# A change to a kernel

A Trainium2 kernel in raw Bass. Each change is traced through the code before it is run; then its result is given, and at the end why.

## The inputs

The reference program's inputs, by name, type and shape:

~~~text
L0_attn_a_x: float32 [8, 512, 128]
L0_attn_a_time_maa_x: float32 [128]
L0_attn_a_time_maa_w: float32 [128]
L0_attn_a_time_maa_k: float32 [128]
L0_attn_a_time_maa_v: float32 [128]
L0_attn_a_time_maa_r: float32 [128]
L0_attn_a_time_maa_g: float32 [128]
L0_attn_a_time_maa_w1: float32 [128, 160]
L0_attn_a_time_maa_w2: float32 [5, 32, 128]
L0_attn_a_time_decay: float32 [128]
L0_attn_a_time_decay_w1: float32 [128, 64]
L0_attn_a_time_decay_w2: float32 [64, 128]
L0_attn_a_time_faaaa: float32 [16, 8]
L0_attn_a_W_r: float32 [128, 128]
L0_attn_a_W_k: float32 [128, 128]
L0_attn_a_W_v: float32 [128, 128]
L0_attn_a_W_g: float32 [128, 128]
L0_attn_a_W_o: float32 [128, 128]
L0_attn_a_ln_gamma: float32 [128]
L0_attn_a_ln_beta: float32 [128]
L0_attn_b_Wq: float32 [128, 128]
L0_attn_b_Wk: float32 [128, 128]
L0_attn_b_Wv: float32 [128, 128]
L0_attn_b_Wo: float32 [128, 128]
L0_attn_b_Wqp: float32 [128, 128]
L0_attn_b_Wkp: float32 [128, 128]
L0_attn_b_lambda_raw: float32 [16]
L0_ffn_router_w: float32 [8, 128]
L0_ffn_w1: float32 [8, 256, 128]
L0_ffn_w2: float32 [8, 128, 256]
~~~

## The kernel

This version passes the check below. Parts that the changes do not touch are left out, as marked.

~~~python
from contextlib import ExitStack
import numpy as np
import concourse.bass as bass
from concourse import mybir
ALU = mybir.AluOpType
ACT = mybir.ActivationFunctionType
F32 = mybir.dt.float32
F32R = mybir.dt.float32r
BF16 = mybir.dt.bfloat16
AX_X = mybir.AxisListType.X
P = 128
NB = 8
# ... lines 13 to 18 left out
NE = 8
# ... lines 20 to 23 left out
HC = 2
# ... lines 25 to 124 left out
        self.engine, self.order, self.start, self.each, self.n = engine, order, call * each, each, 0
# ... lines 126 to 177 left out
def rwkv_phase(nc, rows, loads, following, rest):
# ... lines 179 to 185 left out
    with ExitStack() as ctx:
# ... lines 187 to 190 left out
        def sem(name):
            return ctx.enter_context(nc.semaphore(f"rwkv_{name}"))
# ... lines 193 to 200 left out
        xT = sb("xT", [P, T + 1])
# ... lines 202 to 232 left out
        ps_t = ps_p[1]
        prepared = sem("prepared")
        turned = sem("turned")
        xT_ready = sem("xT_ready")
# ... lines 237 to 266 left out
        def _(pe):
            mm = nc.tensor.matmul
            def turn(b, first):
# ... lines 270 to 272 left out
                for t in range(TC):
                    last = nc.tensor.transpose(ps_t[:, t * P:(t + 1) * P], norm.xn[:, t * P:(t + 1) * P], ident[:])
                last.then_inc(turned, 1)
            def product(b, s, n, first, start, width, moving):
# ... lines 277 to 283 left out
                mm(out[0:width, :], w[0:moving.shape[0], start:start + width], moving, start=True,
# ... lines 285 to 289 left out
            def term(b, s, f, first):
# ... lines 291 to 296 left out
                mm(ps_m[(f + s) % 2][:], w[rows, W_LORA2 + f * P:W_LORA2 + (f + 1) * P], src[rows, :],
# ... lines 298 to 314 left out
            def spread_v(b, s, n, first):
# ... lines 316 to 322 left out
                mm(ps_v[n % 2][:], takes, v_high[rows, s, :], start=True, stop=False)
                mm(ps_v[n % 2][:], takes, v_low[rows, s, :], start=False, stop=True).then_inc(vj_done, 1)
            def sum_k(b, half, first):
# ... lines 326 to 328 left out
                for q in range(4):
                    last = mm(ps_y[32 * q:32 * q + 32, :], sel[:, 32 * half:32 * half + 32],
                              rs[:, 4 * half + q, :], start=(half == 0), stop=False)
                last.then_inc(sum_done, 1)
            def add_bonus(b):
                pe.wait_ge(y_order, b * STEPS + BONUS)
                for q in range(4):
                    last = mm(ps_y[32 * q:32 * q + 32, :], ident[:, 32 * q:32 * q + 32], bonus[:], start=False, stop=True)
                last.then_inc(sum_done, 1)
            def sum_ruk(b):
                pe.wait_ge(ruk_ready, b + 1)
                pe.wait_ge(added, b + 1)
                mm(ps_s[:], sel[:, SUM_HEAD:SUM_HEAD + P], ruk[:], start=True, stop=True).then_inc(s_done, 1)
            def centre(b):
                pe.wait_ge(y_copied, b + 1)
                mm(ps_y[:], sel[:, CENTRE:CENTRE + P], y[:], start=True, stop=True).then_inc(s_done, 1)
            def variance(b):
                pe.wait_ge(square_ready, b + 1)
                mm(ps_s[:], sel[:, MEAN_HEAD:MEAN_HEAD + P], square[:], start=True, stop=True).then_inc(s_done, 1)
            def output(b):
                pe.wait_ge(y_order, b * STEPS + GATED)
                for t in range(TC):
                    last = mm(ps_s[:, t * P:(t + 1) * P], z[:, t * P:(t + 1) * P], w[:, W_O:W_O + P],
# ... lines 352 to 402 left out
        def _(act):
# ... lines 404 to 409 left out
            def front(b, s, slot, first=False):
                p = lambda n: ps_p[n % 2]
                if slot == 0:
# ... lines 413 to 415 left out
                    fn(xT[:, 1:T + 1], ps_t[:], ACT.Copy).then_inc(xT_ready, 1)
# ... lines 417 to 483 left out
        def _(pool):
            tt = nc.gpsimd.tensor_tensor
            def front(b, s, slot, first=False):
                if 2 <= slot < 7:
# ... lines 488 to 492 left out
                    tt(xf[:, (f + s) % 2, :], mixed[:, (f + s) % 2, :], xT[:, 1:T + 1], ALU.add).then_inc(xf_ready, 1)
# ... lines 494 to 520 left out
        def _(v):
            tt, ts, stt = nc.vector.tensor_tensor, nc.vector.tensor_scalar, nc.vector.scalar_tensor_tensor
            nc.vector.memset(xT[:, 0:1], 0.0)
# ... lines 524 to 528 left out
            def front(b, s, slot, first=False):
                p = lambda n: ps_p[n % 2]
                if slot == 0:
                    v.wait_ge(xT_ready, b + 1)
                    tt(xx[:], xT[:, 0:T], ps_t[:], ALU.subtract).then_inc(xx_ready, 1)
                    v.wait_ge(xx_ready, b * 2 + 1)
                    stt(xxx[:], xx[:], col[:, MAA_X:MAA_X + 1], xT[:, 1:T + 1], ALU.mult, ALU.add).then_inc(xx_ready, 1)
# ... lines 536 to 608 left out
def attention_stage(nc, x, ident, minus_half, started, loads, norm, following, soft_flat, value_flat, parts_flat, again,
# ... lines 610 to 617 left out
    FULL = 7 * T
# ... lines 619 to 641 left out
    with ExitStack() as ctx:
# ... lines 643 to 646 left out
        def sem(name):
            return ctx.enter_context(nc.semaphore(f"attn_{name}"))
# ... lines 649 to 675 left out
        xT = [flat_probs[:, 2 * FULL + s * T:2 * FULL + (s + 1) * T] for s in range(2)]
        ps_p, ps_q = ps("ps_p", [P, 2, T]), ps("ps_q", [P, 2, T])
        ps_t, ps_v = ps("ps_t", [P, T]), ps("ps_v", [P, T])
        ps_o, ps_f = ps("ps_o", [P, T]), ps("ps_f", [P, T])
        ps_g, ps_h = [ps_p[:, 0, :], ps_p[:, 1, :], ps_t[:]], [ps_q[:, 0, :], ps_q[:, 1, :], ps_v[:]]
        prepared, zeroed, filled = sem("prepared"), sem("zeroed"), sem("filled")
        LAMBDA_READY, COLUMNS_READY, CAST = 1, 2, 3
        turned, xT_ready = sem("turned"), sem("xT_ready")
# ... lines 684 to 801 left out
        def _(pe):
            mm = nc.tensor.matmul
# ... lines 804 to 806 left out
            def turn(n):
                pe.wait_ge(norm.normed, n + 1)
                if n >= 1:
                    pe.wait_ge(xT_ready, n)
                for t in range(TC):
                    last = nc.tensor.transpose(ps_t[:, t * P:(t + 1) * P], norm.xn[:, t * P:(t + 1) * P], ident[:])
                last.then_inc(turned, 1)
            def phases(n):
                pe.wait_ge(xT_ready, n + 1)
                if n >= 1:
                    pe.wait_ge(tanh_done, n)
                for s, at in enumerate((W_QP, W_KP)):
                    last = mm(ps_p[:, s, :], w[:, at:at + P], xT[n % 2], start=True, stop=True)
                last.then_inc(phase_done, 1)
            def queries_and_keys(n):
                if n >= 1:
                    pe.wait_ge(q_copied, n)
                for s, at in enumerate((W_Q, W_K)):
                    last = mm(ps_q[:, s, :], w[:, at:at + P], xT[n % 2], start=True, stop=True)
                last.then_inc(qk_done, 1)
            def values(n):
                if n >= 1:
                    pe.wait_ge(v_copied, n)
                for t in range(TC):
                    last = mm(ps_v[:, t * P:(t + 1) * P], xT[n % 2][:, t * P:(t + 1) * P], w[:, W_V:W_V + P],
                              start=True, stop=True)
                last.then_inc(v_done, 1)
            def mean(name, b):
# ... lines 835 to 837 left out
                mm(ps_f[:], mean_head[:], soft[:, s, :], start=True, stop=True).then_inc(f_done, 1)
            def scores_for_maximum(u, m):
# ... lines 840 to 849 left out
                def score(m, i, **flags):
                    t, h, _ = MAXIMA[m]
                    return mm(tiles(m)[:, i, :], stack[0][q][0:ROWS, h + i, t * P:(t + 1) * P],
                              stack[1][q][0:ROWS, h + i, 0:(t + 1) * P], **flags)
                def close(m, i):
                    t = MAXIMA[m][0]
                    return mm(tiles(m)[:, i, t * P:(t + 1) * P], ident_b[:], mask[:], start=False, stop=True)
                if part == 0:
                    free(m)
                    mm(tiles(m), ident_b[:], mask[:].unsqueeze(1).broadcast_to([P, 4, P]), start=True, stop=False)
# ... lines 860 to 885 left out
            def scores(b, q, k):
# ... lines 887 to 890 left out
                def tile(at, h, j):
                    width = T - j * P
                    return mm(ps_h[n % 3][:, at:at + width], stack[1][q][:, h, j * P:(j + 1) * P],
# ... lines 894 to 906 left out
            def weigh_values(b, g, j):
# ... lines 908 to 913 left out
                for hh in range(4):
                    last = mm(ps_o[32 * hh:32 * hh + 32, j * P:T], v_ones[:, b % 2, j, 4 * g + hh, :],
# ... lines 916 to 930 left out
            def project(b):
                use("FW", b)
                for t in range(TC):
                    last = mm(ps_f[:, t * P:(t + 1) * P], oT[:, t * P:(t + 1) * P], w[:, W_O:W_O + P],
# ... lines 935 to 1002 left out
        def _(act):
            fn = nc.scalar.activation
            def turned_copy(n):
# ... lines 1006 to 1008 left out
                fn(xT[n % 2], ps_t[:], ACT.Copy).then_inc(xT_ready, 1)
# ... lines 1010 to 1091 left out
            def round_weights(n):
                _, w1_cols, w2_cols = again.tiles
                w1_high, _, w2_high, _ = split
# ... lines 1095 to 1098 left out
                if n < 4:
                    cols = slice(n * T, (n + 1) * T)
                    fn(w1_high[:, cols], w1_cols[:, cols], ACT.Copy).then_inc(high_ready[0], 1)
# ... lines 1102 to 1279 left out
        def _(v):
# ... lines 1281 to 1329 left out
            def split_weights(n):
                _, w1_cols, w2_cols = again.tiles
                w1_high, w1_low, w2_high, w2_low = split
                v.wait_ge(high_ready[0], 3 * NB + n + 1)
                if n < 4:
                    cols = slice(n * T, (n + 1) * T)
                    last = tt(w1_low[:, cols], w1_cols[:, cols], w1_high[:, cols].bitcast(F32), ALU.subtract)
# ... lines 1337 to 1454 left out
                scale_circle(1, s, 2)
            for k in range(-8, 0):
                features(2, k)
            for b in range(NB):
                for q in range(2):
                    for k in SLOTS:
                        u = b * 2 + q + 1
                        if u < 2 * NB:
                            take(u, maxima_at(k))
                        between(b, q, k)
            normalise("E1", LAST)
            add_output(LAST)
def moe_phase(nc, phase, rows, loads, norm, ready=None, following=None, output=None):
    x, ident, minus_half, codes, started = rows.x, rows.ident, rows.minus_half, rows.codes, rows.started
    HT = HC * T
    GATE_STEPS = 16
    EARLY = 4
    PIECES = 4
    PIECE = NE * HC * P // PIECES
    WEIGHED_AT = {3: [0], 4: [1, 2], 5: [3, 4]}
    WHEN = {
        1: dict(stats=(0, 0), scale=(0, 0), turn=(0, 1), copies=(0, 1), route=(0, 2), gates=[(0, 2 + n) for n in range(5)],
                fold=(0, 7)),
        2: dict(stats=(0, 1), scale=(0, 2), turn=(0, 3), copies=(0, 4), route=(1, 0), gates=[(1, n) for n in range(5)],
                fold=(1, 5)),
        3: dict(stats=(1, 0), scale=(1, 1), turn=(1, 2), copies=(1, 3), route=(1, 6),
                gates=[(1, 6), (1, 7), (2, 0), (2, 1), (2, 2)], fold=(2, 3)),
    }
    for later in range(4, NB):
        c = later - 2
        WHEN[later] = dict(stats=(c, 0), scale=(c, 1), turn=(c, 2), copies=(c, 3), route=(c, 4),
                           gates=[(c, 5), (c, 6), (c, 7), (c + 1, 0), (c + 1, 1)], fold=(c + 1, 2))
    OUT_SLOT, ADD_SLOT = 5, 6
    def due(stage, b, e):
        return [c for c in WHEN if WHEN[c][stage] == (b, e)]
    def gates_due(b, e):
        return [(c, n) for c in WHEN for n, place in enumerate(WHEN[c]["gates"]) if place == (b, e)]
    def sums_through(g):
        return g // NE * (NE - 1) + g % NE
    with ExitStack() as ctx:
        def sb(name, shape, dt=F32):
            return ctx.enter_context(nc.sbuf_tensor(f"{phase}_{name}", shape, dt))
        def ps(name, shape=(P, 512), dt=F32):
            return ctx.enter_context(nc.psum_tensor(f"{phase}_{name}", list(shape), dt))
        def sem(name):
            return ctx.enter_context(nc.semaphore(f"{phase}_{name}"))
        scratch = [nc.dram_tensor(f"{phase}_gates{s}", (NE * TC, P), F32, kind="Internal").ap() for s in range(2)]
        router, w1_cols, w2_cols = loads.tiles
        if ready is None:
            w1_high, w1_low = (sb(name, [P, NE * HC * P], F32R)[:] for name in ("w1_high", "w1_low"))
            w2_high, w2_low = (sb(name, [P, NE * C], F32R)[:] for name in ("w2_high", "w2_low"))
        else:
            w1_high, w1_low, w2_high, w2_low = ready
        xT = sb("xT", [P, T])
        x_high = sb("x_high", [P, 3, T], F32R)
        x_low = sb("x_low", [P, 3, T], F32R)
        logits = sb("logits", [P, TC, NE])
        code = sb("code", [P, TC, NE])
        first = sb("first", [P, TC, NE])
        second = sb("second", [P, TC, NE])
        rest = sb("rest", [P, TC, NE])
        top = sb("top", [P, 4, TC])
        gap = sb("gap_of_two", [P, TC])
        tanh_gap = sb("tanh_gap", [P, TC])
        share = sb("share", [P, 2, TC])
        gate = sb("gate", [P, NE, TC])
        gate_rows = sb("gate_rows", [NE * TC, P])
        gate_all = sb("gate_all", [P, 2, NE, T])
        hidden = sb("hidden", [P, 2, HT])
        hidden_high = sb("hidden_high", [P, 2, T], F32R)
        hidden_low = sb("hidden_low", [P, 2, T], F32R)
        early_y = sb("early_y", [P, EARLY, T])
        gated = sb("gated", [P, 3, T])
        total = sb("total", [P, 2, T])
        ps_t = ps("ps_t")
        ps_r = ps("ps_r")
        ps_h = [[ps(f"ps_h{s}{k}") for k in range(HC)] for s in range(2)]
        ps_y = [ps(f"ps_y{s}") for s in range(2)]
        if ready is None:
            rounded, split = sem("rounded"), sem("split")
# ... lines 1535 to 1541 stand in the diff
        gate_turned = sem("gate_turned")
        gate_rows_ready = sem("gate_rows_ready")
        gate_kept = sem("gate_kept")
        gate_landed = [[sem(f"gate_landed{s}{half}") for half in range(2)] for s in range(2)]
        up_done = sem("up_done")
        gelu_done = sem("gelu_done")
        down_done = sem("down_done")
        gated_ready = sem("gated_ready")
        summed = sem("summed")
        out_turned = sem("out_turned")
        added = sem("added")
        def w1_piece(n):
            return slice(n * PIECE, (n + 1) * PIECE)
        def w2_first_halves(n):
            half = slice(n * NE // 2, (n + 1) * NE // 2)
            return (w2_cols[:].rearrange("p (e k c) -> p e k c", e=NE, k=HC)[:, half, 0, :],
                    w2_high.rearrange("p (e c) -> p e c", e=NE)[:, half, :],
                    w2_low.rearrange("p (e c) -> p e c", e=NE)[:, half, :])
        block = ctx.enter_context(nc.Block())
        @block.sync
        def _(sp):
            def store(b):
                out, stored = output
                sp.wait_ge(added, b + 1)
                batch = slice(b * T, (b + 1) * T)
                sp.dma_start(out[:, batch], x[:, batch]).then_inc(stored, 16)
            for c in range(NB):
                sp.wait_ge(gate_rows_ready, c + 1)
                sp.dma_start(scratch[c % 2], gate_rows[:]).then_inc(gate_kept, 16)
                sp.wait_ge(gate_kept, 16 * (c + 1))
                if c >= 2:
                    sp.wait_ge(gated_ready, NE * (c - 1))
                for e in range(NE):
                    row = scratch[c % 2][e * TC:(e + 1) * TC, :].rearrange("t p -> (t p)")
                    sp.dma_start(gate_all[:, c % 2, e, :], row.partition_broadcast(P)).then_inc(gate_landed[c % 2][e // 4], 16)
                if output is not None and c >= 3:
                    store(c - 3)
            if output is not None:
                for b in range(NB - 3, NB):
                    store(b)
                sp.wait_ge(output[1], 16 * NB)
        @block.tensor
        def _(pe):
            mm = nc.tensor.matmul
            def turn(c):
# ... lines 1587 to 1599 stand in the diff
                    last = mm(ps_r[:, t * NE:(t + 1) * NE], xT[:, t * P:(t + 1) * P], router[:], start=True, stop=True)
                last.then_inc(logits_done, 1)
            def fold(c):
                pe.wait_ge(gate_order, (c + 1) * GATE_STEPS)
                nc.tensor.transpose(ps_r[0:NE * TC, P:2 * P], gate[:].rearrange("p e t -> p (e t)"),
                                    ident[:]).then_inc(gate_turned, 1)
# ... lines 1606 to 1612 stand in the diff
                    if g >= 2:
                        pe.wait_ge(gelu_done, (g - 2) * HC + k + 1)
# ... lines 1615 to 1622 stand in the diff
                    pe.wait_ge(y_kept, g - 1)
                elif g >= 2:
                    pe.wait_ge(gated_ready, g - 1)
                first, second = slice(e * C, (e + 1) * C), slice((e * HC + 1) * C, (e * HC + 2) * C)
                pe.wait_ge(gelu_done, g * HC + 2)
                mm(ps_y[s][:], w2_cols[:, second], hidden[:, s, T:], start=True, stop=False)
                pe.wait_ge(low_ready, g + 1)
                if ready is None and g in (0, NE // 2):
                    pe.wait_ge(split, W2_STEP[g // (NE // 2)])
                mm(ps_y[s][:], w2_low[:, first], hidden_high[:, s, :], start=False, stop=False)
                mm(ps_y[s][:], w2_high[:, first], hidden_high[:, s, :], start=False, stop=False)
                mm(ps_y[s][:], w2_high[:, first], hidden_low[:, s, :], start=False, stop=True).then_inc(down_done, 1)
# ... lines 1635 to 1640 stand in the diff
                    last = nc.tensor.transpose(ps_t[:, t * P:(t + 1) * P], total[:, b % 2, t * P:(t + 1) * P], ident[:])
# ... lines 1642 to 1649 stand in the diff
                    g = b * NE + e
                    for c in due("turn", b, e):
                        turn(c)
                    for c in due("route", b, e):
                        route(c)
                    for c in due("fold", b, e):
                        fold(c)
                    if e == OUT_SLOT and b >= 1:
                        turn_out(b - 1)
                    if g + 2 < NB * NE:
                        up(g + 2)
                    if g == 0:
                        fold(0)
                    down(g)
            turn_out(NB - 1)
        @block.scalar
        def _(act):
            fn = nc.scalar.activation
            def copies(c):
# ... lines 1669 to 1678 stand in the diff
            def copy_gate(c):
                act.wait_ge(gate_turned, c + 1)
                if c >= 1:
                    act.wait_ge(gate_kept, 16 * c)
                nc.scalar.copy(gate_rows[:], ps_r[0:NE * TC, P:2 * P]).then_inc(gate_rows_ready, 1)
            def gelu(g):
                s = g % 2
                if g >= 2:
                    act.wait_ge(down_done, g - 1)
                act.wait_ge(up_done, g * HC + 1)
                fn(hidden[:, s, 0:T], ps_h[s][0][:], ACT.Gelu)
                fn(hidden_high[:, s, :], ps_h[s][0][:], ACT.Gelu).then_inc(gelu_done, 1)
                act.wait_ge(up_done, g * HC + 2)
                fn(hidden[:, s, T:], ps_h[s][1][:], ACT.Gelu).then_inc(gelu_done, 1)
            def round_w1(n):
                nc.scalar.copy(w1_high[:, w1_piece(n)], w1_cols[:, w1_piece(n)]).then_inc(rounded, 1)
            def round_w2(n):
                source, high, _ = w2_first_halves(n)
                nc.scalar.copy(high, source).then_inc(rounded, 1)
            def keep_y(g):
                act.wait_ge(down_done, g + 1)
                nc.scalar.copy(early_y[:, g, :], ps_y[g % 2][:]).then_inc(y_kept, 1)
            nc.scalar.preload_act_table_set("gelu_and_others")
            copies(0)
            if ready is None:
                loads.wait(act)
                round_w1(0)
                round_w2(0)
                for n in range(1, PIECES):
                    round_w1(n)
                round_w2(1)
            for b in range(NB):
                for e in range(NE):
                    g = b * NE + e
                    gelu(g)
                    if g == 0:
                        halve_gap(0)
                    if g == 1:
                        copy_gate(0)
                    if 2 <= g < EARLY + 2:
                        keep_y(g - 2)
                    for c in due("copies", b, e):
                        copies(c)
                    for c, n in gates_due(b, e):
                        if n == 3:
                            halve_gap(c)
                    for c in due("fold", b, e):
                        copy_gate(c)
        @block.gpsimd
        def _(pool):
            for b in range(NB):
                for e in range(NE):
                    for c in due("stats", b, e):
                        norm.on_pool(pool, c)
            if following is not None:
                following.on_pool(pool, 0)
        @block.vector
        def _(v):
            tt, ts, tr = nc.vector.tensor_tensor, nc.vector.tensor_scalar, nc.vector.tensor_reduce
            stt = nc.vector.scalar_tensor_tensor
            wide = lambda column: column.unsqueeze(2).broadcast_to([P, TC, NE])
            codes_by_tile = codes[:].rearrange("p (t e) -> p t e", t=TC)
            def low_x(c):
                v.wait_ge(x_high_ready, c + 1)
                if c >= 3:
                    v.wait_ge(up_done, (c - 2) * NE * HC)
                tt(x_low[:, c % 3, :], ps_t[:], x_high[:, c % 3, :].bitcast(F32), ALU.subtract).then_inc(x_low_ready, 1)
            def scale(c):
                norm.scale(v, c, (transposed, c) if c else None)
            def gates(c, part):
                at = c * GATE_STEPS
                if part == 0:
                    v.wait_ge(logits_done, c + 1)
                    nc.vector.tensor_copy(logits[:], ps_r[:, 0:TC * NE]).then_inc(gate_order, 1)
                    v.wait_ge(gate_order, at + 1)
                    tr(top[:, 0, :], logits[:], AX_X, ALU.max).then_inc(gate_order, 1)
                    v.wait_ge(gate_order, at + 2)
                    tt(first[:], logits[:], wide(top[:, 0, :]), ALU.is_equal).then_inc(gate_order, 1)
                if part == 1:
                    v.wait_ge(gate_order, at + 3)
# ... lines 1759 to 1811 left out
            def add(b):
                v.wait_ge(out_turned, b + 1)
                rows_of = x[:, b * T:(b + 1) * T]
                tt(rows_of, rows_of, ps_t[:], ALU.add).then_inc(added, 1)
            def split_w1(n):
                v.wait_ge(rounded, W1_STEP[n])
                cols = w1_piece(n)
                tt(w1_low[:, cols], w1_cols[:, cols], w1_high[:, cols].bitcast(F32), ALU.subtract).then_inc(split, 1)
# ... lines 1820 to 1928 left out
~~~

## The check

Each version is built for the chip and then run in the instruction-level simulator with its race detector on. The run must end, and the outputs must be finite and agree with the reference within bounds. A version can fail by a data race, a semaphore race, a deadlock, NaN or inf, wrong values, a read of memory that it has not written, or a refusal by the build. The simulator fills memory that was never written with NaN and refuses most reads of bytes that still belong to an earlier tile. The race detector takes semaphore waits and drains, with what follows from them, as order. Queue order serves between TensorE's matmuls and transposes, except in the row-tile case below; on another engine it does not order a compute instruction's write after an earlier compute instruction's read, whatever the distance. It also counts as data races, when nothing orders them, two engines on one PSUM bank and 32-partition quadrant, reads included; two matmuls from different row tiles of one tiling mode into one bank and quadrant; and two Pool instructions in which different Q7 cores both read or both write the same 16 partitions, the cores being counted from each operand's start partition. A wait on an engine's compute instruction covers its earlier compute instructions. Most reads of SBUF or PSUM bytes last written under another tensor's name are refused, padding included.

## Change 1, to the kernel above

~~~diff
--- before.py
+++ after.py
@@ -1535,7 +1535,7 @@
         W1_STEP, W2_STEP = (1, 3, 4, 5), (2, 6)
         low_ready, y_kept = sem("low_ready"), sem("y_kept")
         transposed = sem("transposed")
-        x_high_ready, x_low_ready = sem("x_high_ready"), sem("x_low_ready")
+        x_high_ready, x_low_ready, xT_ready = sem("x_high_ready"), sem("x_low_ready"), sem("xT_ready")
         logits_done = sem("logits_done")
         gate_order = sem("gate_order")
         tanh_ready = sem("tanh_ready")
@@ -1587,13 +1587,14 @@
                 pe.wait_ge(norm.normed, c + 1)
                 if c >= 1:
                     pe.wait_ge(x_low_ready, c)
+                    pe.wait_ge(xT_ready, c)
                 if c >= 4:
                     pe.wait_ge(added, c - 3)
                 for t in range(TC):
                     last = nc.tensor.transpose(ps_t[:, t * P:(t + 1) * P], norm.xn[:, t * P:(t + 1) * P], ident[:])
                 last.then_inc(transposed, 1)
             def route(c):
-                pe.wait_ge(x_high_ready, c + 1)
+                pe.wait_ge(xT_ready, c + 1)
                 if c >= 1:
                     pe.wait_ge(gate_rows_ready, c)
                 for t in range(TC):
@@ -1606,7 +1607,7 @@
             def up(g):
                 c, e = g // NE, g % NE
                 if e == 0:
-                    pe.wait_ge(x_low_ready, c + 1)
+                    pe.wait_ge(x_high_ready, c + 1)
                 if ready is None and c == 0 and e % 2 == 0:
                     pe.wait_ge(split, W1_STEP[e // 2])
                 for k in range(HC):
@@ -1615,8 +1616,10 @@
                     cols = slice((e * HC + k) * P, (e * HC + k + 1) * P)
                     out = ps_h[g % 2][k]
                     mm(out[:], w1_high[:, cols], x_high[:, c % 3, :], start=True, stop=False)
-                    mm(out[:], w1_high[:, cols], x_low[:, c % 3, :], start=False, stop=False)
-                    mm(out[:], w1_low[:, cols], x_high[:, c % 3, :], start=False, stop=True).then_inc(up_done, 1)
+                    mm(out[:], w1_low[:, cols], x_high[:, c % 3, :], start=False, stop=False)
+                    if e == 0 and k == 0:
+                        pe.wait_ge(x_low_ready, c + 1)
+                    mm(out[:], w1_high[:, cols], x_low[:, c % 3, :], start=False, stop=True).then_inc(up_done, 1)
             def down(g):
                 e, s = g % NE, g % 2
                 if 2 <= g < EARLY + 2:
@@ -1635,6 +1638,7 @@
             def turn_out(b):
                 pe.wait_ge(summed, (b + 1) * (NE - 1))
                 pe.wait_ge(x_low_ready, min(b + 3, NB - 1) + 1)
+                pe.wait_ge(xT_ready, min(b + 3, NB - 1) + 1)
                 if b >= 1:
                     pe.wait_ge(added, b)
                 for t in range(TC):
@@ -1642,8 +1646,8 @@
                 last.then_inc(out_turned, 1)
             turn(0)
             loads.wait(pe)
+            up(0)
             route(0)
-            up(0)
             up(1)
             for b in range(NB):
                 for e in range(NE):
@@ -1669,10 +1673,10 @@
                 act.wait_ge(transposed, c + 1)
                 if c >= 1:
                     act.wait_ge(logits_done, c)
-                nc.scalar.copy(xT[:], ps_t[:])
                 if c >= 3:
                     act.wait_ge(up_done, (c - 2) * NE * HC)
                 nc.scalar.copy(x_high[:, c % 3, :], ps_t[:]).then_inc(x_high_ready, 1)
+                nc.scalar.copy(xT[:], ps_t[:]).then_inc(xT_ready, 1)
             def halve_gap(c):
                 act.wait_ge(gate_order, c * GATE_STEPS + 9)
                 fn(tanh_gap[:], gap[:], ACT.Tanh, scale=0.5).then_inc(tanh_ready, 1)
~~~

### Trace

1. The diff, hunk by hunk.
- Hunk 1: a new semaphore `xT_ready` in `moe_phase`.
- Hunk 2: `turn(c)` gains `pe.wait_ge(xT_ready, c)` for c >= 1; `route(c)` waits on `xT_ready` at c + 1 instead of `x_high_ready`. Touches `ps_t`, `xT`, `ps_r`.
- Hunk 3: `up(g)` at e == 0 waits on `x_high_ready` instead of `x_low_ready`.
- Hunk 4: the second and third matmuls into `ps_h[g % 2][k]` swap; the `x_low_ready` wait moves before the third, for e == 0 and k == 0.
- Hunk 5: `turn_out(b)` gains a wait on `xT_ready` at `min(b + 3, NB - 1) + 1`. Touches `ps_t`.
- Hunk 6: the TensorE prologue becomes `up(0)`, `route(0)`, `up(1)`.
- Hunk 7: in `copies(c)` the copy `ps_t` to `xT` moves from before the `x_high` copy to after it and increments `xT_ready`.

2. Geometry of `ps_t`. It is `ps("ps_t")` with the default shape `(P, 512)` in F32: 2 KiB per partition, one bank, all four quadrants. Every access to `ps_t[:]` covers the whole bank. Its readers in this phase are ScalarE in `copies(c)` (twice), VectorE in `low_x(c)` and VectorE in `add(b)`.

3. Readers of `ps_t` before the change. ScalarE ran `copy(xT[:], ps_t[:])`, then `copy(x_high[:, c % 3, :], ps_t[:]).then_inc(x_high_ready, 1)`. VectorE's `low_x(c)` runs `v.wait_ge(x_high_ready, c + 1)` and then `tt(x_low[:, c % 3, :], ps_t[:], x_high[...], ALU.subtract)`. A wait on an engine's compute instruction covers its earlier compute instructions, so that single wait put both ScalarE reads before the VectorE read.

4. Readers after the change. ScalarE runs, in queue order:
- `nc.scalar.copy(x_high[:, c % 3, :], ps_t[:]).then_inc(x_high_ready, 1)`
- `nc.scalar.copy(xT[:], ps_t[:]).then_inc(xT_ready, 1)`

`low_x` is not in the diff. Its waits remain `x_high_ready >= c + 1` and, for c >= 3, `up_done >= (c - 2) * NE * HC`. Is the `xT` copy ordered against the read of `ps_t` in `low_x(c)`?

5. Trip c = 0. `turn(0)` brings `transposed` to 1. ScalarE passes `transposed >= 1` and copies into `x_high[:, 0, :]`; `x_high_ready` becomes 1. The `xT` copy follows with no wait in front of it and reads `ps_t`. VectorE's `low_x(0)` needs only `x_high_ready >= 1` and reads `ps_t` as well. The wait covers the `x_high` copy and what precedes it, not the `xT` copy that follows it.

6. Can the `xT` copy come after `low_x(0)` by some chain? That needs a ScalarE wait, before the copy, on something following `x_low_ready`. For c = 0 the only wait in `copies` is `transposed >= 1`, which comes from `turn(0)`, earlier than both reads. The instructions ahead of it are the table preload only. No such chain exists.

7. Can `low_x(0)` come after the `xT` copy by some chain? That needs a VectorE wait, ahead of `low_x(0)` in its queue, on something that follows `xT_ready >= 1`, such as `logits_done` from `route(0)`, or `rounded`, which ScalarE increments after `copies(0)` when `ready is None`. The VectorE program order lies in lines 1820 to 1928, which are left out.
- `logits_done >= 1`: in the new prologue `route(0)` stands after `up(0)`, and `up(0)` holds `pe.wait_ge(x_low_ready, 1)`. If `gates(0, 0)` stood before `low_x(0)` on VectorE, the three would wait in a ring. So this wait cannot order the pair in a run that ends.
- `rounded`: `split_w1(n)` waits on it, and exists only for `ready is None`. Its place relative to `low_x(0)` is not printed, so a later trip has to be tested.

8. Middle trip c = 4, with `WHEN[4]`: turn (2, 2), copies (2, 3), route (2, 4). ScalarE runs `gelu(19)`, then `copies(4)`: waits `transposed >= 5`, `logits_done >= 4`, `up_done >= 2 * 8 * 2 = 32`. `low_x(4)` waits `x_high_ready >= 5` and `up_done >= 32`. The count 32 is reached by `up(15)`, issued at g = 13, long before `turn(4)` at g = 18. Neither wait follows the other engine's read. The only waiters on `xT_ready >= 5` are `route(4)` at g = 20, `turn_out(1)` at (2, 5) with min(4, 7) + 1 = 5, and `turn(5)` at (3, 2). The next ScalarE increment after the copy is in `gelu(20)`. VectorE would have to wait on work from g = 20 or later before `low_x(4)`; no printed line does so. Trip c = 7 has the same form: copies at (5, 3), `x_high_ready >= 8`, `up_done >= 80`, met by `up(39)` issued at g = 37.

9. What the pair counts as. The check counts two engines on one PSUM bank and quadrant as a data race, reads included. The Trainium skill, page "PSUM — Partial Sum Buffer", states that a ScalarE read with a VectorE read on one bank and quadrant raises the collision error, and that colliding readers mostly get wrong data. The `xT` copy and `low_x(c)` are such a pair, both released by the same increment of `x_high_ready`.

10. Writers of `ps_t`. `turn(c)` waits `x_low_ready >= c` and `xT_ready >= c`, which cover both readers of batch c - 1. `turn_out(b)` waits both at min(b + 3, 7) + 1: 4 for b = 0, 8 for b = 4 to 7. `turn_out(0)` runs at (1, 5) and `copies(3)` at (1, 3), so the count 4 is reachable. `add(b)` follows `out_turned`, hence the `xT` copy. These are closed by the two new waits.

11. `xT` in SBUF. `route(c)` reads it behind `xT_ready >= c + 1`, attached to the writing copy. The overwrite in `copies(c)` stands behind `logits_done >= c`, from `route(c - 1)`. Both directions hold.

12. `up(g)`. The first two matmuls read `x_high` behind `x_high_ready >= c + 1`; the third reads `x_low` behind `x_low_ready >= c + 1` at k = 0, and later matmuls stand behind that wait in the TensorE queue. `start=True` is still first. `up_done` stays on the last matmul of the group, and the Trainium skill, page "TensorE: Matmul & The Clock Gate", states that matmuls end in program order. The sum has the same three terms.

13. Prologue liveness. `up(0)` needs `x_high_ready >= 1`, `split >= 1` when `ready is None`, and `x_low_ready >= 1`; none of the printed producers waits on `route(0)`. `gelu(0)` needs `up_done >= 1`, `halve_gap(0)` needs `gate_order >= 9` after `route(0)`, which needs only `xT_ready >= 1`. The printed lines form no ring. `xT_ready` has one incrementing engine, eight increments, in order.

14. Weighing. The writer side of `ps_t`, `xT` and the accumulation groups are ordered. The ScalarE read of `ps_t` for `xT` and the VectorE read in `low_x(c)` lost their order when the copy moved behind the `x_high_ready` increment, and no printed wait restores it on any trip. A deadlock through unprinted VectorE order is only possible. The run is expected to stop on the PSUM bank conflict on `ps_t`, at c = 0 or a following batch.

Verdict before the run: it fails with a data race (chance of passing: 4 in 100).

### Result

The version failed with a data race.

~~~text
PsumBankConflict: PSUM bank conflict (core 0): DVE READ(moe0_ps_t) and the earlier Activation READ(moe0_ps_t) both use PSUM bank 0, partitions 0-31, and nothing orders them: the earlier instruction is Activation instruction #155 and engine DVE is only synchronized with Activation instructions through #154.
Prior Instruction I-3522 : ACT TensorCopy out=[dt.float32@moe0_xT_set:[[512, 128], [1, 512]]] in=[dt.float32@moe0_ps_t_set:[[512, 128], [1, 512]]]  update:S[moe0_xT_ready]++1
Current Instruction I-4013 : DVE TensorTensor wait:S[moe0_x_high_ready]>=1 out=[dt.float32r@moe0_x_low_set:[[1536, 128], [1, 512]]] in=[dt.float32@moe0_ps_t_set:[[512, 128], [1, 512]], dt.float32@moe0_x_high_set:[[1536, 128], [1, 512]]] op=AluOpType.subtract  update:S[moe0_x_low_ready]++1
~~~

## Trying a fix

Step 5 found it: DVE I-4013 is `low_x(0)`, released by `x_high_ready` >= 1, which covers Activation only through #154, while I-3522, the `xT` copy, is #155. `low_x(c)` has to wait on `xT_ready`, whose increment covers both copies and leaves their new order intact.

~~~diff
--- before.py
+++ after.py
@@ -1744,5 +1744,5 @@
             codes_by_tile = codes[:].rearrange("p (t e) -> p t e", t=TC)
             def low_x(c):
-                v.wait_ge(x_high_ready, c + 1)
+                v.wait_ge(xT_ready, c + 1)
                 if c >= 3:
                     v.wait_ge(up_done, (c - 2) * NE * HC)
~~~

On every trip `xT_ready` >= c + 1 puts both ScalarE reads of `ps_t` and the write of `x_high` before `low_x(c)`. The `xT` copy waits for nothing after the `x_high` increment, so no new ring arises. Since `low_x(0)` ran, it does not stand behind `logits_done`. The remaining risk is unprinted: `gates(0, 0)` ahead of `split_w1(0)` on VectorE would deadlock with `up(0)` before `route(0)`. That order seems less likely. Chance of passing: 84 in 100.

The patched version passed the check.

The run confirms that moving `low_x(c)` to `xT_ready` removes the conflict, and that the feared deadlock over the left-out VectorE order does not occur in the check; the patched version was not run on a chip. The patch cures the fault. It gives up only the early start of `low_x` beside the `xT` copy, which was the conflict. The waits on `xT_ready` added to `turn` and `turn_out` are now implied by `x_low_ready`.

## Why change 1 failed

The check counts two engines on one PSUM bank and 32-partition quadrant as a race, reads included. A semaphore wait on an engine's compute instruction covers the instruction that carries the increment and the earlier compute instructions of its engine, never a later one. In the original kernel the `xT` copy stood before the increment of `x_high_ready`, so the single wait in `low_x(c)` covered both ScalarE reads.

A chip would be harmed too whenever the two reads overlap (not run). The Trainium skill, page "PSUM — Partial Sum Buffer", gives status 1004 for such a collision.

The trace in hindsight. The forecast before the first run was right. Steps 5 and 6 decided it.

Step 8 is false in "The next ScalarE increment after the copy is in `gelu(20)`": `WHEN[3]` has `fold=(2, 3)`, so `copy_gate(3)` increments `gate_rows_ready` first, at g = 19. Its "from g = 20 or later" is false for the same reason: a VectorE wait on what follows that increment would have served as well. Step 9 is false in "both released by the same increment": of the two, only `low_x` waits on `x_high_ready`; the `xT` copy waits on nothing after the `x_high` copy.

Steps 7 and 8 rested on the left-out VectorE order. The message settles step 7's doubt for `moe0`: `rounded` did not order the pair at c = 0. The possible deadlock that step 14 left open did not occur in the run of the patched version. The failing run stopped at c = 0, so the later batches that step 8 traces were not shown to race.

To carry over. When a PSUM read is moved behind the instruction that carries a semaphore increment, list the other engines released by that increment, directly or through later waits, and check whether any of them touches the same bank and quadrant with nothing else ordering it against the moved read. Two reads collide as well.
